# A change to a kernel

A Trainium2 kernel in raw Bass. Each change is traced through the code before it is run; then its result is given, and at the end why.

## The inputs

The reference program's inputs, by name, type and shape:

~~~text
dense_ctx: float32 [2048, 16]
ids: int32 [2048, 16]
tbl_0: float32 [1000, 256]
tbl_1: float32 [1250, 256]
tbl_2: float32 [1000, 256]
tbl_3: float32 [12500, 256]
tbl_4: float32 [1000, 256]
tbl_5: float32 [1250, 256]
tbl_6: float32 [1250, 256]
tbl_7: float32 [12500, 256]
tbl_8: float32 [1000, 256]
tbl_9: float32 [12500, 256]
tbl_10: float32 [12500, 256]
tbl_11: float32 [12500, 256]
tbl_12: float32 [1250, 256]
tbl_13: float32 [1250, 256]
tbl_14: float32 [12500, 256]
tbl_15: float32 [1250, 256]
W_top1: float32 [64, 512]
b_top1: float32 [512]
W_top2: float32 [512, 256]
b_top2: float32 [256]
W_top3: float32 [256, 1]
L0_rec_Ws: float32 [3, 16, 256]
L0_rec_bs: float32 [3, 16]
~~~

## The kernel

This version passes the check below.

~~~python
from contextlib import ExitStack
import numpy as np
import concourse.bass as bass
from concourse import mybir
F32 = mybir.dt.float32
I32 = mybir.dt.int32
U32 = mybir.dt.uint32
ALU = mybir.AluOpType
ACT = mybir.ActivationFunctionType
P = 128
NF = 16
E = 256
HALVES = 2
NL = 3
NQ = 4
QF = NF // NQ
GROUPS = 4
GR = P // GROUPS
BANK = 512
BLOCK = QF * QF * P
UNITS = ((1, 0), (2, 0), (2, 1), (3, 0), (3, 1), (3, 2))
NU = len(UNITS)
PARTS = ("u0", "u1", "u2", "sq", "u3", "u4", "u5", "i0", "i1")
PAIRS = (("u0", "u1"), ("u2", "sq"), ("u3", "u4"), ("u5",), ("i0", "i1"))
LAST_PARTS = ("u0", "u1", "u2", "sq", "u3", "i0", "u4", "i1", "u5")
LAST_PAIRS = (("u0", "u1"), ("u2", "sq"), ("u3", "u4"), ("i0", "i1"), ("u5",))
NPARTS, NPAIRS = len(PARTS), len(PAIRS)
TILES = NQ * HALVES
TBANK = {(0, 0): 2, (0, 1): 2, (1, 0): 2, (1, 1): 0, (2, 0): 1, (2, 1): 2, (3, 0): 0, (3, 1): 1}
TFORMER = {(0, 0): (2, 1), (0, 1): (0, 0), (1, 0): (0, 1), (1, 1): (3, 0),
           (2, 0): (3, 1), (2, 1): (1, 0), (3, 0): (1, 1), (3, 1): (2, 0)}
FIRST_TBANK = TBANK | {(0, 0): 0, (0, 1): 1}
FIRST_TFORMER = {(1, 1): (0, 0), (2, 0): (0, 1), (2, 1): (1, 0), (3, 0): (1, 1), (3, 1): (2, 0)}
FIRST_READ = (1, 0)
WARM = {"first": 28, "second": 22, "last": 14, "tail": 10, "end": 8}
PROD_RING = 3
INTRA = 6
VECTOR_INNER = (1,)
PIECES = 2
OP = NF // PIECES
SLICES = 4
TURN = ("feat", "mlp_a", "mlp_b", "yt", "mlp_c")
MLP_SLOTS = ("mlp_a", "mlp_b", "mlp_c")
MLP_GROUP = 4
MLP_STEPS = 7
TAIL_GROUPS = (3, 1)
LAST_OP = 4
TAIL_MOVERS = (("scalar",) * 4 + ("vector",) * 3,
               ("scalar", "vector", "scalar", "vector", "scalar", "vector", "scalar"))
TAIL_ORDER = tuple((0, i) for i in range(6)) + tuple((1, i) for i in range(4)) + ((0, 6), (1, 4), (1, 5), (1, 6))
VECTOR_SUMS = {(2, 2): 8, (1, 1): 7, (1, 2): 8}
def build(nc, tables, ids, w0t, w12t, bias0, bias12, dense, w1, b1, w2, b2, w3,
          identity, sel0, fold, y_out):
    NB = ids.shape[1] // NF
    H1, H2 = w1.shape[1], w2.shape[2]
    M1, M2 = H1 // P, H2 // P
    KH = w1.shape[0]
    ND = dense.shape[0]
    NT = NB // MLP_GROUP - 1
    LAST = NB - 1
    MC = MLP_GROUP * P
    with ExitStack() as ctx:
        def sb(name, shape, dt=F32):
            return ctx.enter_context(nc.sbuf_tensor(name, shape, dt))
        def ps(name, shape):
            return ctx.enter_context(nc.psum_tensor(name, shape, F32))
        def sem(name):
            return ctx.enter_context(nc.semaphore(name))
        x_rows = sb("x_rows", [P, 2, NF, E])
        xt = sb("xt", [P, 2, HALVES, NF, P])
        sq = sb("sq", [P, HALVES, NF * P])
        prod = sb("prod", [P, PROD_RING, HALVES, BLOCK])
        intra = sb("intra", [P, 2, HALVES, 2, INTRA * P])
        relu0 = sb("relu0", [P, 2, BANK])
        zs_sb = sb("zs_sb", [P, P])
        yt_sb = sb("yt_sb", [P, QF, P])
        z_all = sb("z_all", [P, 2, NL, NF])
        y_last = sb("y_last", [P, QF, GROUPS, 2, LAST_OP])
        outer = sb("outer", [P, PIECES, OP, NF * NF])
        feat = sb("feat", [KH, NB * P])
        h1 = sb("h1", [P, M1, MC])
        h2 = sb("h2", [P, M2, MC])
        y_row = sb("y_row", [1, MC])
        zeros = sb("zeros", [P, NF * NF])
        ids_sb = sb("ids_sb", [P, NB * NF], I32)
        w0_sb = sb("w0_sb", [P, HALVES, 2, GR])
        w12_sb = sb("w12_sb", [P, HALVES, GR])
        bias0_sb = sb("bias0_sb", [P, 1])
        bias12_sb = sb("bias12_sb", [P, 2, NF])
        ident = sb("ident", [P, P])
        sel0_sb = sb("sel0_sb", [P, 3, GR])
        fold_sb = sb("fold_sb", [P, NF])
        w1_sb = sb("w1_sb", [KH, H1])
        b1_sb = sb("b1_sb", [P, M1])
        w2_sb = sb("w2_sb", [P, M1, H2])
        b2_sb = sb("b2_sb", [P, M2])
        w3_sb = sb("w3_sb", [P, M2])
        t_ps = ps("t_ps", [P, 3, QF, P])
        z_ps = ps("z_ps", [P, 2, BANK])
        y_ps = ps("y_ps", [P, QF, GROUPS, 2, NF])
        turn_ps = ps("turn_ps", [P, BANK])
        zs_ps = ps("zs_ps", [P, BANK])
        ident_loaded = sem("ident_loaded")
        setup_loaded = sem("setup_loaded")
        ids_first = sem("ids_first")
        ids_loaded = sem("ids_loaded")
        mlp_loaded = sem("mlp_loaded")
        gathered = [[sem(f"gathered{par}{q}") for q in range(NQ)] for par in range(2)]
        transposed = sem("transposed")
        copied = sem("copied")
        squared = sem("squared")
        multiplied = sem("multiplied")
        pool_multiplied = sem("pool_multiplied")
        intra_first = sem("intra_first")
        intra_done = sem("intra_done")
        intra_shared = sem("intra_shared")
        contracted = sem("contracted")
        rectified = sem("rectified")
        summed = sem("summed")
        zs_moved = sem("zs_moved")
        folded = sem("folded")
        z0_moved = sem("z0_moved")
        z_ready = sem("z_ready")
        y_turned = sem("y_turned")
        outer_done = sem("outer_done")
        y_copied = sem("y_copied")
        pool_outer = sem("pool_outer")
        sliced = sem("sliced")
        zeroed = sem("zeroed")
        vector_summed = sem("vector_summed")
        vector_moved = sem("vector_moved")
        turn_ready = sem("turn_ready")
        turn_moved = sem("turn_moved")
        tail_ready = sem("tail_ready")
        tail_moved = sem("tail_moved")
        stored = sem("stored")
        SETUP_LOADS = 6
        MLP_LOADS = 6
        GATHER = 16 * QF
        block = ctx.enter_context(nc.Block())
        def tile(b, q, half):
            return TILES * b + HALVES * q + half
        def pairs_of(b):
            return LAST_PAIRS if b == LAST else PAIRS
        def part(b, name):
            return NPARTS * b + (LAST_PARTS if b == LAST else PARTS).index(name)
        def tbank(b, q, half):
            return (FIRST_TBANK if b == 0 else TBANK)[q, half]
        def copies(b, q, half):
            return tile(b, q, 1 - half if (b, q) == (0, FIRST_READ[0]) else half) + 1
        def weights_of(names):
            return 1 if "sq" in names else 3 - len(names) if len(names) == 1 else 0
        def pair_no(b, k):
            return NPAIRS * b + k
        def product(b, u, half):
            return HALVES * (NU * b + u) + half
        def last_unit():
            return x_rows[:, (LAST - 1) % 2, :, :].rearrange("p (h f) e -> p h (f e)", h=HALVES)
        def unit_part(m):
            return part(m // NU, f"u{m % NU}")
        def vector_sums(b, layer):
            return VECTOR_SUMS.get((NB - b, layer), 0)
        def z_count(b, layer):
            n = 2 * NF * b + NF * layer
            return n - vector_count(b, layer)
        def vector_count(b, layer):
            return sum(n for (back, at), n in VECTOR_SUMS.items() if (NB - back, at) <= (b, layer))
        def slices(b, layer):
            return SLICES if (b, layer) < (LAST - 1, 2) else 0
        def op(b):
            return LAST_OP if b == LAST else OP
        def vector_channels(b):
            return NF - LAST_OP if b == LAST else NF
        def piece(b, layer, o):
            return 2 * PIECES * b + vector_channels(b) // op(b) * (layer - 1) + o // op(b)
        def mlp_slot(frame, kind):
            t, at = divmod(frame - MLP_GROUP - 1, MLP_GROUP)
            s = MLP_SLOTS.index(kind)
            if t < 0 or frame > LAST:
                return None
            if kind == "mlp_c":
                done = t if frame == LAST else t - 1
                return (done, M1 + M2, range(M2)) if done >= 0 and (at == 0 or frame == LAST) else None
            if at < 2:
                return t, 2 * at + s, range(1)
            if frame == LAST:
                return t, M1 + s, range(M1)
            return t, M1 + at - 2, range(M1 // 2 * s, M1 // 2 * (s + 1))
        def ends_step(frame, kind):
            at = mlp_slot(frame, kind)
            return at is not None and at[2].stop in (1, M2 if at[1] == M1 + M2 else M1)
        def has_turn(frame, kind):
            if kind == "feat":
                return 0 <= frame - 2 < NB
            if kind in MLP_SLOTS:
                return ends_step(frame, kind)
            return frame < NB
        def turn(frame, kind):
            before = sum(has_turn(f, k) for f in range(frame) for k in TURN)
            return before + sum(has_turn(frame, k) for k in TURN[:TURN.index(kind)])
        def mlp_turn(t, i):
            for frame in range(NB):
                for kind in MLP_SLOTS:
                    if ends_step(frame, kind) and mlp_slot(frame, kind)[:2] == (t, i):
                        return turn(frame, kind)
        def tail_moves(g, i, engine):
            return sum(TAIL_MOVERS[at][step] == engine for at, step in TAIL_ORDER[:TAIL_ORDER.index((g, i))])
        def wait_tail_moved(waiter, g, i):
            engine = TAIL_MOVERS[g][i]
            moved = {"scalar": tail_moved, "vector": vector_moved}[engine]
            waiter.wait_ge(moved, tail_moves(g, i, engine) + 1)
        def tail_bank(g, i):
            lo, hi = tail_columns(g)
            n = hi - lo
            if i == M1 + M2:
                at = 0 if g == 0 else MC - n
                return t_ps[0:1, 2 if g == 0 else 0, :, :].rearrange("p f s -> p (f s)")[:, at:at + n]
            if g == 0 and i < 3:
                return t_ps[:, i, :, :].rearrange("p f s -> p (f s)")[:, 0:n]
            if g == 0:
                return (z_ps[:, 0, 0:n], z_ps[:, 1, 0:n], zs_ps[:, 0:n])[i - 3]
            if i < 2:
                return t_ps[:, i, :, :].rearrange("p f s -> p (f s)")[:, 0:n]
            return (z_ps[:, 0, 0:n], z_ps[:, 1, 0:n], zs_ps[:, 0:n], turn_ps[:, 0:n])[i - 2]
        def tail_columns(g):
            first = sum(TAIL_GROUPS[:g]) * P
            return first, first + TAIL_GROUPS[g] * P
        @block.sync
        def _(sp):
            sp.dma_start(ids_sb[:, 0:NF], ids[:, 0:NF]).then_inc(ids_first, 16)
            sp.dma_start(ident[:, :], identity).then_inc(ident_loaded, 16)
            sp.wait_ge(gathered[0][0], GATHER)
            sp.dma_start(ids_sb[:, NF:], ids[:, NF:]).then_inc(ids_loaded, 16)
            sp.dma_start(w0_sb[:, :, :, :], w0t).then_inc(setup_loaded, 16)
            sp.dma_start(bias0_sb[:, :], bias0).then_inc(setup_loaded, 16)
            sp.dma_start(sel0_sb[:, :, :], sel0).then_inc(setup_loaded, 16)
            sp.dma_start(w12_sb[:, :, :], w12t).then_inc(setup_loaded, 16)
            sp.dma_start(bias12_sb[:, :, :], bias12).then_inc(setup_loaded, 16)
            sp.dma_start(fold_sb[:, :], fold).then_inc(setup_loaded, 16)
            sp.wait_ge(gathered[0][NQ - 1], GATHER)
            sp.dma_start(feat[KH - ND:KH, :], dense).then_inc(mlp_loaded, 16)
            sp.dma_start(w1_sb[:, :], w1).then_inc(mlp_loaded, 16)
            sp.dma_start(b1_sb[:, :], b1).then_inc(mlp_loaded, 16)
            sp.dma_start(w2_sb[:, :, :], w2).then_inc(mlp_loaded, 16)
            sp.dma_start(b2_sb[:, :], b2).then_inc(mlp_loaded, 16)
            sp.dma_start(w3_sb[:, :], w3).then_inc(mlp_loaded, 16)
            for t in range(NT):
                sp.wait_ge(turn_moved, mlp_turn(t, MLP_STEPS - 1) + 1)
                sp.dma_start(y_out[:, t * MC:(t + 1) * MC], y_row[:, :]).then_inc(stored, 16)
            for g in range(len(TAIL_GROUPS)):
                lo, hi = tail_columns(g)
                wait_tail_moved(sp, g, MLP_STEPS - 1)
                sp.dma_start(y_out[:, NT * MC + lo:NT * MC + hi], y_row[:, lo:hi]).then_inc(stored, 16)
            sp.wait_ge(stored, 16 * (NT + len(TAIL_GROUPS)))
        @block.gpsimd
        def _(pool):
            def gather(b, first, last):
                if not b < NB:
                    return
                par = b % 2
                for f in range(first, last):
                    if b >= 2 and (f == first or f % QF == 0):
                        pool.wait_ge(transposed, tile(b - 2, f // QF, 1) + 1)
                    pool.indirect_dma_start(
                        out=x_rows[:, par, f, :], out_offset=None, in_=tables[f],
                        in_offset=bass.IndirectOffsetOnAxis(ap=ids_sb[:, NF * b + f:NF * b + f + 1].bitcast(U32), axis=0),
                    ).then_inc(gathered[par][f // QF], 16)
            def inner_pairs(b, pair, apart):
                pool.wait_ge(copied, tile(b, 2 * pair + 1, 1) + 1)
                pool.wait_ge(contracted, part(b - 1, f"i{pair}") + 1)
                x = xt[:, b % 2, :, 2 * pair * QF:(2 * pair + 2) * QF, :].rearrange("p h (q i) s -> p h q (i s)", i=QF)
                q = 1 if pair == 0 and b in VECTOR_INNER else 0
                for d in apart:
                    at = sum(QF - nearer for nearer in range(1, d)) * P
                    n = (QF - d) * P
                    pool.tensor_tensor(intra[:, pair, :, q:, at:at + n], x[:, :, q:, 0:n],
                                       x[:, :, q:, d * P:d * P + n], ALU.mult).then_inc(intra_done, 1)
            def multiply_last_unit(half):
                q, r = UNITS[NU - 1]
                pool.wait_ge(copied, tile(LAST, q, half) + 1)
                pool.wait_ge(transposed, tile(LAST - 1, NQ - 1, 1) + 1)
                pool.tensor_tensor(
                    last_unit()[:, half, :].rearrange("p (f g s) -> p f g s", f=QF, g=QF),
                    xt[:, LAST % 2, half, q * QF:(q + 1) * QF, :].unsqueeze(2).to_broadcast([P, QF, QF, P]),
                    xt[:, LAST % 2, half, r * QF:(r + 1) * QF, :].unsqueeze(1).to_broadcast([P, QF, QF, P]),
                    ALU.mult).then_inc(pool_multiplied, 1)
            def outer_last(layer):
                if layer == 1:
                    pool.wait_ge(y_copied, 1)
                    pool.wait_ge(z0_moved, NB)
                pool.wait_ge(z_ready, z_count(LAST, layer - 1))
                pool.wait_ge(vector_summed, vector_count(LAST, layer - 1))
                o = NF - LAST_OP
                y = y_last[:, :, :, layer - 1, :].rearrange("p f c o -> p o (f c)")
                pool.tensor_tensor(
                    outer[:, o // OP, o % OP:o % OP + LAST_OP, :].rearrange("p o (f g) -> p o f g", f=NF),
                    y.unsqueeze(3).to_broadcast([P, LAST_OP, NF, NF]),
                    z_all[:, LAST % 2, layer - 1, :].unsqueeze(1).unsqueeze(1).to_broadcast([P, LAST_OP, NF, NF]),
                    ALU.mult).then_inc(pool_outer, 1)
            pool.wait_ge(ids_first, 16)
            gather(0, 0, NF)
            pool.wait_ge(ids_loaded, 16)
            gather(1, 0, NF)
            gather(2, 0, QF)
            for b in range(1, NB):
                inner_pairs(b, 0, (1,))
                gather(b + 1, QF, 2 * QF)
                inner_pairs(b, 0, (2, 3))
                gather(b + 1, 2 * QF, 3 * QF)
                inner_pairs(b, 1, (1,))
                gather(b + 1, 3 * QF, NF)
                inner_pairs(b, 1, (2, 3))
                gather(b + 2, 0, QF)
            multiply_last_unit(0)
            multiply_last_unit(1)
            outer_last(1)
            outer_last(2)
        @block.vector
        def _(dve):
            def multiply(b, u):
                q, r = UNITS[u]
                par = b % 2
                m = NU * b + u
                for half in range(HALVES):
                    if (b, q, half) == (0, *FIRST_READ):
                        dve.wait_ge(transposed, tile(b, q, half) + 1)
                    else:
                        dve.wait_ge(copied, copies(b, q, half))
                    if half == 0 and m >= PROD_RING:
                        dve.wait_ge(contracted, unit_part(m - PROD_RING) + 1)
                    dve.tensor_tensor(
                        prod[:, m % PROD_RING, half, :].rearrange("p (f g s) -> p f g s", f=QF, g=QF),
                        t_ps[:, tbank(b, q, half), :, :].unsqueeze(2).to_broadcast([P, QF, QF, P]),
                        xt[:, par, half, r * QF:(r + 1) * QF, :].unsqueeze(1).to_broadcast([P, QF, QF, P]),
                        ALU.mult).then_inc(multiplied, 1)
            def inner_pairs_first(q):
                dve.wait_ge(copied, tile(0, q, 1) + 1)
                x = xt[:, 0, :, q * QF:(q + 1) * QF, :].rearrange("p h i s -> p h (i s)")
                at = 0
                for d in (1, 2, 3):
                    n = (QF - d) * P
                    dve.tensor_tensor(intra[:, q // 2, :, q % 2, at:at + n], x[:, :, 0:n], x[:, :, d * P:d * P + n],
                                      ALU.mult).then_inc(intra_first, 1)
                    at += n
            def inner_pairs_shared(b):
                if b not in VECTOR_INNER:
                    return
                dve.wait_ge(copied, tile(b, 0, 1) + 1)
                dve.wait_ge(contracted, part(b - 1, "i0") + 1)
                x = xt[:, b % 2, :, 0:QF, :].rearrange("p h i s -> p h (i s)")
                at = 0
                for d in (1, 2, 3):
                    n = (QF - d) * P
                    dve.tensor_tensor(intra[:, 0, :, 0, at:at + n], x[:, :, 0:n], x[:, :, d * P:d * P + n],
                                      ALU.mult).then_inc(intra_shared, 1)
                    at += n
            def outer_piece(b, layer, o):
                if not 0 <= b < NB:
                    return
                n = op(b)
                m = NF - slices(b, layer)
                if m < NF:
                    dve.wait_ge(sliced, SLICES * (2 * b + layer))
                else:
                    if layer == 1:
                        dve.wait_ge(z0_moved, b + 1)
                        dve.wait_ge(y_turned, b + 1)
                        if b == LAST:
                            dve.wait_ge(y_copied, 1)
                    dve.wait_ge(z_ready, z_count(b, layer - 1))
                    dve.wait_ge(vector_summed, vector_count(b, layer - 1))
                y = y_ps[:, :, :, layer - 1, o:o + n].rearrange("p f c o -> p o (f c)")
                dve.tensor_tensor(
                    outer[:, o // OP, o % OP:o % OP + n, :].rearrange("p o (f g) -> p o f g", f=NF)[:, :, :, 0:m],
                    y.unsqueeze(3).to_broadcast([P, n, NF, m]),
                    z_all[:, b % 2, layer - 1, 0:m].unsqueeze(1).unsqueeze(1).to_broadcast([P, n, NF, m]),
                    ALU.mult).then_inc(outer_done, 1)
            def outer_pieces(b, layer):
                for o in range(0, vector_channels(b), op(b)):
                    outer_piece(b, layer, o)
            def vector_sum(b, layer, first, last):
                dve.wait_ge(zeroed, 1)
                for o in range(first, last):
                    if o < vector_channels(b):
                        dve.wait_ge(outer_done, piece(b, layer, o) + 1)
                    else:
                        dve.wait_ge(pool_outer, layer)
                    dve.scalar_tensor_tensor(
                        outer[:, o // OP, o % OP, :], outer[:, o // OP, o % OP, :],
                        bias12_sb[:, layer - 1, o:o + 1], zeros[:, :], ALU.add, ALU.max,
                        accum_out=z_all[:, b % 2, layer, o:o + 1]).then_inc(vector_summed, 1)
            def tail_vector_move(g, i):
                lo, hi = tail_columns(g)
                src = tail_bank(g, i)
                dve.wait_ge(tail_ready, TAIL_ORDER.index((g, i)) + 1)
                if i == M1 + M2:
                    dve.wait_ge(stored, 16 * NT)
                    dve.tensor_copy(y_row[:, lo:hi], src).then_inc(vector_moved, 1)
                    return
                out, bias = (h1[:, i, lo:hi], b1_sb[:, i:i + 1]) if i < M1 else (h2[:, i - M1, lo:hi], b2_sb[:, i - M1:i - M1 + 1])
                dve.tensor_scalar(out, src, bias, 0.0, ALU.add, ALU.max).then_inc(vector_moved, 1)
            dve.memset(zeros[:, :], 0.0).then_inc(zeroed, 1)
            for frame in range(LAST):
                b = frame
                if b == 0:
                    inner_pairs_first(0)
                multiply(b, 0)
                if b == 0:
                    inner_pairs_first(1)
                multiply(b, 1)
                multiply(b, 2)
                if b == 0:
                    inner_pairs_first(2)
                outer_pieces(b - 1, 1)
                multiply(b, 3)
                multiply(b, 4)
                multiply(b, 5)
                if b == 0:
                    inner_pairs_first(3)
                inner_pairs_shared(b)
                outer_pieces(b - 1, 2)
            multiply(LAST, 0)
            multiply(LAST, 1)
            multiply(LAST, 2)
            multiply(LAST, 3)
            outer_pieces(LAST - 1, 1)
            multiply(LAST, 4)
            outer_pieces(LAST - 1, 2)
            vector_sum(LAST - 1, 2, 8, 16)
            outer_pieces(LAST, 1)
            vector_sum(LAST, 1, 9, 16)
            outer_pieces(LAST, 2)
            vector_sum(LAST, 2, 8, 16)
            tail_vector_move(0, 4)
            tail_vector_move(0, 5)
            tail_vector_move(1, 1)
            tail_vector_move(1, 3)
            tail_vector_move(0, 6)
            tail_vector_move(1, 5)
        @block.scalar
        def _(act):
            def copy_tile(b, q, half):
                if not b < NB:
                    return
                act.wait_ge(transposed, tile(b, q, half) + 1)
                if (b, q, half) == (0, *FIRST_READ):
                    act.wait_ge(multiplied, product(b, 0, half) + 1)
                if (q, half) == (0, 0) and b >= 2:
                    act.wait_ge(multiplied, product(b - 1, 0, 0))
                    act.wait_ge(turn_ready, turn(b - 2, "yt") + 1)
                    if b == 2:
                        act.wait_ge(intra_first, 3 * NQ)
                    else:
                        act.wait_ge(intra_done, INTRA * (b - 2))
                    if b - 2 in VECTOR_INNER:
                        act.wait_ge(intra_shared, 3 * (VECTOR_INNER.index(b - 2) + 1))
                act.activation(xt[:, b % 2, half, q * QF:(q + 1) * QF, :], t_ps[:, tbank(b, q, half), :, :],
                               ACT.Copy).then_inc(copied, 1)
            def square(b, half):
                if half == 0:
                    act.wait_ge(copied, tile(b, 3, 1) + 1)
                    if b > 0:
                        act.wait_ge(contracted, part(b - 1, "sq") + 1)
                act.activation(sq[:, half, :], xt[:, b % 2, half, :, :].rearrange("p f s -> p (f s)"),
                               ACT.Square).then_inc(squared, 1)
            def rectify(b, k):
                if not 0 <= b < NB:
                    return
                m = pair_no(b, k)
                act.wait_ge(contracted, part(b, pairs_of(b)[k][-1]) + 1)
                if m >= 2:
                    act.wait_ge(summed, m - 1)
                n = INTRA * 2 // GROUPS * P if pairs_of(b)[k][0] == "i0" else BANK
                act.activation(relu0[:, m % 2, 0:n], z_ps[:, m % 2, 0:n], ACT.Relu,
                               bias=bias0_sb[:, :]).then_inc(rectified, 1)
            def move_zs(b):
                if not 0 <= b < NB:
                    return
                act.wait_ge(summed, pair_no(b, NPAIRS - 1) + 1)
                act.activation(zs_sb[:, :], zs_ps[:, 0:P], ACT.Copy).then_inc(zs_moved, 1)
            def move_z0(b):
                if not 0 <= b < NB:
                    return
                act.wait_ge(folded, b + 1)
                act.activation(z_all[:, b % 2, 0, :], zs_ps[:, P:P + NF], ACT.Copy).then_inc(z0_moved, 1)
            def move_yt(b):
                if not b < NB:
                    return
                act.wait_ge(turn_ready, turn(b, "yt") + 1)
                act.activation(yt_sb[:, :, :].rearrange("p f s -> p (f s)"), turn_ps[:, :],
                               ACT.Copy).then_inc(turn_moved, 1)
            def slice_outer(b, layer):
                if b < 0 or slices(b, layer) == 0:
                    return
                if layer == 1:
                    act.wait_ge(z0_moved, b + 1)
                    act.wait_ge(y_turned, b + 1)
                if layer == 2 or b > 0:
                    act.wait_ge(z_ready, z_count(b, layer - 1))
                y = y_ps[:, :, :, layer - 1, :].rearrange("p f c o -> p o (f c)")
                out = outer[:, :, :, :].rearrange("p k i (f g) -> p (k i) f g", f=NF)
                for g in range(NF - SLICES, NF):
                    act.activation(out[:, :, :, g], y, ACT.Copy,
                                   scale=z_all[:, b % 2, layer - 1, g:g + 1]).then_inc(sliced, 1)
            def sum_outer(b, layer, first, last):
                if not 0 <= b < NB:
                    return
                for o in range(first, min(last, NF - vector_sums(b, layer))):
                    if o == first or o % op(b) == 0:
                        act.wait_ge(outer_done, piece(b, layer, o) + 1)
                    act.activation(outer[:, o // OP, o % OP, :], outer[:, o // OP, o % OP, :], ACT.Relu,
                                   bias=bias12_sb[:, layer - 1, o:o + 1],
                                   accum_out=z_all[:, b % 2, layer, o:o + 1]).then_inc(z_ready, 1)
            def move_feat(b):
                if not 0 <= b < NB:
                    return
                act.wait_ge(turn_ready, turn(b + 2, "feat") + 1)
                act.activation(feat[0:NL * NF, b * P:(b + 1) * P], turn_ps[0:NL * NF, 0:P],
                               ACT.Copy).then_inc(turn_moved, 1)
            def copy_y_last():
                act.wait_ge(y_turned, NB)
                act.activation(y_last[:, :, :, :, :], y_ps[:, :, :, :, NF - LAST_OP:NF], ACT.Copy).then_inc(y_copied, 1)
            def mlp_move(t, i):
                act.wait_ge(turn_ready, mlp_turn(t, i) + 1)
                if t == 0 and i == 0:
                    act.wait_ge(mlp_loaded, 16 * MLP_LOADS)
                if i < M1:
                    act.activation(h1[:, i, :], turn_ps[:, :], ACT.Relu,
                                   bias=b1_sb[:, i:i + 1]).then_inc(turn_moved, 1)
                elif i < M1 + M2:
                    act.activation(h2[:, i - M1, :], turn_ps[:, :], ACT.Relu,
                                   bias=b2_sb[:, i - M1:i - M1 + 1]).then_inc(turn_moved, 1)
                else:
                    if t > 0:
                        act.wait_ge(stored, 16 * t)
                    act.activation(y_row[:, :], turn_ps[0:1, :], ACT.Copy).then_inc(turn_moved, 1)
            def tail_move(g, i):
                lo, hi = tail_columns(g)
                src = tail_bank(g, i)
                act.wait_ge(tail_ready, TAIL_ORDER.index((g, i)) + 1)
                if i < M1:
                    act.activation(h1[:, i, lo:hi], src, ACT.Relu,
                                   bias=b1_sb[:, i:i + 1]).then_inc(tail_moved, 1)
                elif i < M1 + M2:
                    act.activation(h2[:, i - M1, lo:hi], src, ACT.Relu,
                                   bias=b2_sb[:, i - M1:i - M1 + 1]).then_inc(tail_moved, 1)
                else:
                    act.activation(y_row[:, lo:hi], src, ACT.Copy).then_inc(tail_moved, 1)
            def mlp_in(frame, kind):
                if ends_step(frame, kind):
                    mlp_move(*mlp_slot(frame, kind)[:2])
            for q, half in ((0, 0), (0, 1), (1, 1), (1, 0), (2, 0)):
                copy_tile(0, q, half)
            act.wait_ge(setup_loaded, 16 * SETUP_LOADS)
            for frame in range(LAST):
                b = frame
                sum_outer(b - 2, 2, OP // 2, OP)
                copy_tile(b, 2, 1)
                rectify(b - 1, 4)
                sum_outer(b - 2, 2, OP, OP + OP // 2)
                move_zs(b - 1)
                sum_outer(b - 2, 2, OP + OP // 2, NF)
                move_z0(b - 1)
                copy_tile(b, 3, 0)
                slice_outer(b - 1, 1)
                copy_tile(b, 3, 1)
                rectify(b, 0)
                move_feat(b - 2)
                square(b, 0)
                square(b, 1)
                mlp_in(frame, "mlp_a")
                sum_outer(b - 1, 1, 0, OP // 2)
                copy_tile(b + 1, 0, 0)
                sum_outer(b - 1, 1, OP // 2, OP)
                mlp_in(frame, "mlp_b")
                sum_outer(b - 1, 1, OP, OP + OP // 2)
                sum_outer(b - 1, 1, OP + OP // 2, NF)
                copy_tile(b + 1, 0, 1)
                slice_outer(b - 1, 2)
                rectify(b, 1)
                rectify(b, 2)
                copy_tile(b + 1, 1, 0)
                copy_tile(b + 1, 1, 1)
                move_yt(b)
                sum_outer(b - 1, 2, 0, OP // 2)
                rectify(b, 3)
                mlp_in(frame, "mlp_c")
                copy_tile(b + 1, 2, 0)
            sum_outer(LAST - 2, 2, 4, 8)
            copy_tile(LAST, 2, 1)
            sum_outer(LAST - 2, 2, 8, 12)
            rectify(LAST - 1, 4)
            sum_outer(LAST - 2, 2, 12, 16)
            copy_tile(LAST, 3, 0)
            move_zs(LAST - 1)
            move_feat(LAST - 2)
            rectify(LAST, 0)
            copy_tile(LAST, 3, 1)
            move_z0(LAST - 1)
            square(LAST, 0)
            square(LAST, 1)
            slice_outer(LAST - 1, 1)
            mlp_in(LAST, "mlp_a")
            rectify(LAST, 1)
            sum_outer(LAST - 1, 1, 0, 4)
            sum_outer(LAST - 1, 1, 4, 8)
            sum_outer(LAST - 1, 1, 8, 12)
            sum_outer(LAST - 1, 1, 12, 16)
            mlp_in(LAST, "mlp_b")
            rectify(LAST, 2)
            rectify(LAST, 3)
            sum_outer(LAST - 1, 2, 0, 4)
            rectify(LAST, 4)
            move_yt(LAST)
            move_zs(LAST)
            sum_outer(LAST - 1, 2, 4, 8)
            copy_y_last()
            move_z0(LAST)
            mlp_in(LAST, "mlp_c")
            move_feat(LAST - 1)
            sum_outer(LAST, 1, 0, 2)
            sum_outer(LAST, 1, 2, 4)
            sum_outer(LAST, 1, 4, 6)
            sum_outer(LAST, 1, 6, 8)
            tail_move(0, 0)
            sum_outer(LAST, 1, 8, 10)
            tail_move(0, 1)
            tail_move(0, 2)
            tail_move(0, 3)
            sum_outer(LAST, 2, 0, 2)
            sum_outer(LAST, 2, 2, 4)
            sum_outer(LAST, 2, 4, 6)
            sum_outer(LAST, 2, 6, 8)
            move_feat(LAST)
            tail_move(1, 0)
            tail_move(1, 2)
            tail_move(1, 4)
            tail_move(1, 6)
        @block.tensor
        def _(pe):
            def transpose_tile(b, q, half):
                if not b < NB:
                    return
                par = b % 2
                if half == 0:
                    pe.wait_ge(gathered[par][q], GATHER * (b // 2 + 1))
                fq, fhalf = FIRST_TFORMER.get((q, half), (NQ, 0)) if b == 0 else TFORMER[q, half]
                fb = b if (fq, fhalf) < (q, half) else b - 1
                if fb >= 0:
                    pe.wait_ge(copied, copies(fb, fq, fhalf))
                    if fq > 0:
                        pe.wait_ge(multiplied, product(fb, UNITS.index((fq, fq - 1)), fhalf) + 1)
                for i in range(QF):
                    mm = pe.transpose(t_ps[:, tbank(b, q, half), i, :],
                                      x_rows[:, par, q * QF + i, half * P:(half + 1) * P], ident[:, :])
                mm.then_inc(transposed, 1)
            def contract(b, name):
                if not 0 <= b < NB:
                    return
                pairs = pairs_of(b)
                k = next(i for i, names in enumerate(pairs) if name in names)
                slot = pairs[k].index(name)
                m = pair_no(b, k)
                if slot == 0 and m >= 2:
                    pe.wait_ge(rectified, m - 1)
                if name[0] == "i":
                    pair = int(name[1])
                    if b == 0:
                        pe.wait_ge(intra_first, 3 * 2 * (pair + 1))
                    else:
                        pe.wait_ge(intra_done, INTRA * (b - 1) + 3 * (pair + 1))
                    if pair == 0 and b in VECTOR_INNER:
                        pe.wait_ge(intra_shared, 3 * (VECTOR_INNER.index(b) + 1))
                    src = intra[:, pair, :, :, :].rearrange("p h q n -> p h (q n)")
                elif name == "sq":
                    pe.wait_ge(squared, HALVES * (b + 1))
                    src = sq
                elif (b, name) == (LAST, f"u{NU - 1}"):
                    pe.wait_ge(pool_multiplied, 1)
                    src = last_unit()
                else:
                    u = int(name[1])
                    pe.wait_ge(multiplied, product(b, u, 1) + 1)
                    src = prod[:, (NU * b + u) % PROD_RING, :, :]
                n = src.shape[2] // GROUPS
                for half in range(HALVES):
                    if half == 1 and (b, name) == (LAST, f"u{NU - 1}"):
                        pe.wait_ge(pool_multiplied, HALVES)
                    for j in range(GROUPS):
                        mm = pe.matmul(z_ps[j * GR:(j + 1) * GR, m % 2, 0:n], w0_sb[:, half, slot, :],
                                       src[:, half, j * n:(j + 1) * n],
                                       start=(slot == 0 and half == 0),
                                       stop=(slot == len(pairs[k]) - 1 and half == HALVES - 1))
                mm.then_inc(contracted, 1)
            def sum_pairs(b, k):
                if not 0 <= b < NB:
                    return
                m = pair_no(b, k)
                pe.wait_ge(rectified, m + 1)
                if k == 0 and b > 0:
                    pe.wait_ge(z0_moved, b)
                n = INTRA * 2 // GROUPS if pairs_of(b)[k][0] == "i0" else GROUPS
                for c in range(n):
                    mm = pe.matmul(zs_ps[c * GR:(c + 1) * GR, 0:P], sel0_sb[:, weights_of(pairs_of(b)[k]), :],
                                   relu0[:, m % 2, c * P:(c + 1) * P],
                                   start=(k == 0), stop=(k == NPAIRS - 1), skip_group_check=True)
                mm.then_inc(summed, 1)
            def fold_z0(b):
                if not 0 <= b < NB:
                    return
                pe.wait_ge(zs_moved, b + 1)
                pe.matmul(zs_ps[:, P:P + NF], zs_sb[:, :], fold_sb[:, :], start=True, stop=True).then_inc(folded, 1)
            def form_yt(b):
                if not b < NB:
                    return
                pe.wait_ge(turn_moved, turn(b, "yt"))
                pe.wait_ge(copied, tile(b, 3, 1) + 1)
                for half in range(HALVES):
                    for c in range(GROUPS):
                        mm = pe.matmul(turn_ps[c * GR:(c + 1) * GR, :], w12_sb[:, half, :],
                                       xt[:, b % 2, half, c * QF:(c + 1) * QF, :],
                                       start=(half == 0), stop=(half == HALVES - 1))
                mm.then_inc(turn_ready, 1)
            def turn_y(b):
                if not 0 <= b < NB:
                    return
                pe.wait_ge(turn_moved, turn(b, "yt") + 1)
                if b > 0:
                    pe.wait_ge(outer_done, piece(b - 1, 2, NF - 1) + 1)
                for f in range(QF):
                    mm = pe.transpose(y_ps[:, f, :, :, :].rearrange("p c l o -> p (c l o)"), yt_sb[:, f, :],
                                      ident[:, :])
                mm.then_inc(y_turned, 1)
            def form_feat(b):
                if not 0 <= b < NB:
                    return
                pe.wait_ge(turn_moved, turn(b + 2, "feat"))
                pe.wait_ge(z_ready, z_count(b, 2))
                if vector_sums(b, 2) > 0:
                    pe.wait_ge(vector_summed, vector_count(b, 2))
                pe.transpose(turn_ps[0:NL * NF, 0:P], z_all[:, b % 2, :, :].rearrange("p l o -> p (l o)"),
                             ident[:, :]).then_inc(turn_ready, 1)
            def mlp(t, i, ks):
                pe.wait_ge(turn_moved, mlp_turn(t, i))
                if t == 0 and i == 0:
                    pe.wait_ge(mlp_loaded, 16 * MLP_LOADS)
                if i < M1:
                    mm = pe.matmul(turn_ps[:, :], w1_sb[:, i * P:(i + 1) * P], feat[:, t * MC:(t + 1) * MC],
                                   start=True, stop=True)
                elif i < M1 + M2:
                    for k in ks:
                        mm = pe.matmul(turn_ps[:, :], w2_sb[:, k, (i - M1) * P:(i - M1 + 1) * P], h1[:, k, :],
                                       start=(k == 0), stop=(k == M1 - 1))
                else:
                    for k in range(M2):
                        mm = pe.matmul(turn_ps[0:1, :], w3_sb[:, k:k + 1], h2[:, k, :],
                                       start=(k == 0), stop=(k == M2 - 1))
                if i in (M1, M1 + 1) and ks.stop < M1:
                    return
                mm.then_inc(turn_ready, 1)
            def tail_h1(g, i):
                lo, hi = tail_columns(g)
                if i == 0:
                    pe.wait_ge(turn_moved, turn(LAST + 1 + g, "feat") + 1)
                if g == 0 and i == 0:
                    pe.wait_ge(multiplied, product(LAST, NU - 1, 0))
                    pe.wait_ge(rectified, pair_no(LAST, NPAIRS - 1) + 1)
                if g == 1 and i == M1 - 1:
                    wait_tail_moved(pe, 0, M1)
                pe.matmul(tail_bank(g, i), w1_sb[:, i * P:(i + 1) * P], feat[:, NT * MC + lo:NT * MC + hi],
                          start=True, stop=True).then_inc(tail_ready, 1)
            def tail_h2(g, k):
                lo, hi = tail_columns(g)
                wait_tail_moved(pe, g, k)
                if k == 0:
                    if g == 0:
                        pe.wait_ge(z0_moved, LAST + 1)
                    else:
                        wait_tail_moved(pe, 0, M1 + 1)
                for m in range(M2):
                    mm = pe.matmul(tail_bank(g, M1 + m), w2_sb[:, k, m * P:(m + 1) * P], h1[:, k, lo:hi],
                                   start=(k == 0), stop=(k == M1 - 1))
                    if k == M1 - 1:
                        mm.then_inc(tail_ready, 1)
            def tail_y(g):
                lo, hi = tail_columns(g)
                for k in range(M2):
                    wait_tail_moved(pe, g, M1 + k)
                    mm = pe.matmul(tail_bank(g, M1 + M2), w3_sb[:, k:k + 1], h2[:, k, lo:hi],
                                   start=(k == 0), stop=(k == M2 - 1))
                mm.then_inc(tail_ready, 1)
            def mlp_in(frame, kind):
                at = mlp_slot(frame, kind)
                if at is not None:
                    mlp(*at)
            def keep_warm(when):
                out = t_ps[:, 0, 0, :] if when == "last" else turn_ps[:, 0:P] if when == "end" else zs_ps[:, 0:P]
                for _ in range(WARM[when]):
                    pe.transpose(out, ident[:, :], ident[:, :])
            pe.wait_ge(ident_loaded, 16)
            keep_warm("first")
            transpose_tile(0, 0, 0)
            transpose_tile(0, 0, 1)
            keep_warm("second")
            transpose_tile(0, 1, 0)
            transpose_tile(0, 1, 1)
            transpose_tile(0, 2, 0)
            pe.wait_ge(setup_loaded, 16 * SETUP_LOADS)
            for frame in range(LAST):
                b = frame
                transpose_tile(b, 2, 1)
                contract(b - 1, "i1")
                contract(b, "u0")
                sum_pairs(b - 1, 4)
                transpose_tile(b, 3, 0)
                turn_y(b - 1)
                fold_z0(b - 1)
                contract(b, "u1")
                form_feat(b - 2)
                transpose_tile(b, 3, 1)
                contract(b, "u2")
                mlp_in(frame, "mlp_a")
                transpose_tile(b + 1, 0, 0)
                mlp_in(frame, "mlp_b")
                contract(b, "sq")
                transpose_tile(b + 1, 0, 1)
                contract(b, "u3")
                form_yt(b)
                contract(b, "u4")
                transpose_tile(b + 1, 1, 0)
                transpose_tile(b + 1, 1, 1)
                sum_pairs(b, 0)
                sum_pairs(b, 1)
                contract(b, "u5")
                contract(b, "i0")
                mlp_in(frame, "mlp_c")
                transpose_tile(b + 1, 2, 0)
                sum_pairs(b, 2)
                sum_pairs(b, 3)
            turn_y(LAST - 1)
            transpose_tile(LAST, 2, 1)
            transpose_tile(LAST, 3, 0)
            contract(LAST - 1, "i1")
            contract(LAST, "u0")
            sum_pairs(LAST - 1, 4)
            contract(LAST, "u1")
            form_feat(LAST - 2)
            fold_z0(LAST - 1)
            transpose_tile(LAST, 3, 1)
            mlp_in(LAST, "mlp_a")
            contract(LAST, "u2")
            contract(LAST, "sq")
            contract(LAST, "u3")
            contract(LAST, "i0")
            mlp_in(LAST, "mlp_b")
            sum_pairs(LAST, 0)
            sum_pairs(LAST, 1)
            contract(LAST, "u4")
            contract(LAST, "i1")
            contract(LAST, "u5")
            sum_pairs(LAST, 2)
            form_yt(LAST)
            sum_pairs(LAST, 3)
            keep_warm("last")
            sum_pairs(LAST, 4)
            fold_z0(LAST)
            turn_y(LAST)
            mlp_in(LAST, "mlp_c")
            form_feat(LAST - 1)
            keep_warm("tail")
            tail_h1(0, 0)
            tail_h1(0, 1)
            tail_h1(0, 2)
            tail_h1(0, 3)
            tail_h2(0, 0)
            tail_h2(0, 1)
            tail_h2(0, 2)
            tail_h2(0, 3)
            keep_warm("end")
            form_feat(LAST)
            tail_h1(1, 0)
            tail_h1(1, 1)
            tail_h1(1, 2)
            tail_h1(1, 3)
            tail_y(0)
            tail_h2(1, 0)
            tail_h2(1, 1)
            tail_h2(1, 2)
            tail_h2(1, 3)
            tail_y(1)
def kernel(**inputs):
    import concourse.bacc as bacc
    from concourse.bass_utils import run_bass_kernel_spmd as run
    a = {k: np.asarray(v) for k, v in inputs.items()}
    n = a["ids"].shape[0]
    nb = n // P
    ws = a["L0_rec_Ws"]
    bs = a["L0_rec_bs"]
    kh = a["W_top1"].shape[0]
    w0t = np.zeros((P, HALVES, 2, 2, NF), np.float32)
    bias0 = np.zeros((GROUPS, 2, NF), np.float32)
    bias0[:] = bs[0]
    bias12 = np.zeros((P, 2, NF), np.float32)
    bias12[:] = bs[1:]
    sel0 = np.zeros((GROUPS, 2, NF, 3, GR), np.float32)
    fold = np.zeros((GROUPS, 2, NF, NF), np.float32)
    for u in range(2):
        w0t[:, :, u, u, :] = ws[0].T.reshape(HALVES, P, NF).transpose(1, 0, 2)
    for o in range(NF):
        sel0[:, 0, o, :, o] = 2.0
        sel0[:, 1, o, 0, o] = 2.0
        sel0[:, 1, o, 1, o] = 1.0
        fold[:, 0, o, o] = 1.0
    arrays = {f"tbl_{f}": a[f"tbl_{f}"] for f in range(NF)}
    arrays |= {
        "ids": a["ids"].reshape(nb, P, NF).transpose(1, 0, 2).reshape(P, nb * NF),
        "w0t": w0t.reshape(P, HALVES, 2, GR),
        "w12t": ws[1:].transpose(2, 0, 1).reshape(HALVES, P, GR).transpose(1, 0, 2),
        "bias0": bias0.reshape(P, 1),
        "bias12": bias12,
        "dense": a["dense_ctx"].T,
        "w1": a["W_top1"],
        "b1": a["b_top1"].reshape(-1, P).T,
        "w2": a["W_top2"].reshape(-1, P, a["W_top2"].shape[1]).transpose(1, 0, 2),
        "b2": a["b_top2"].reshape(-1, P).T,
        "w3": a["W_top3"].reshape(-1, P).T,
        "identity": np.eye(P, dtype=np.float32),
        "sel0": sel0.reshape(P, 3, GR),
        "fold": fold.reshape(P, NF),
    }
    arrays = {k: np.ascontiguousarray(v) for k, v in arrays.items()}
    nc = bacc.Bacc("TRN2", target_bir_lowering=False, num_devices=1)
    args = [nc.dram_tensor(f"in_{k}", v.shape, mybir.dt.from_np(v.dtype), kind="ExternalInput").ap()
            for k, v in arrays.items()]
    out = nc.dram_tensor("out_y", (1, n), F32, kind="ExternalOutput").ap()
    build(nc, args[:NF], *args[NF:], out)
    r = run(nc, [{f"in_{k}": v for k, v in arrays.items()}], core_ids=[0])
    return r.results[0]["out_y"].reshape(n, 1)
~~~

## The check

Each version is built for the chip and then run in the instruction-level simulator with its race detector on. The run must end, and the outputs must be finite and agree with the reference within bounds. A version can fail by a data race, a semaphore race, a deadlock, NaN or inf, wrong values, a read of memory that it has not written, or a refusal by the build. The simulator fills memory that was never written with NaN and refuses most reads of bytes that still belong to an earlier tile.

## Change 1, to the kernel above

~~~diff
--- before.py
+++ after.py
@@ -32,7 +32,7 @@
 FIRST_TBANK = TBANK | {(0, 0): 0, (0, 1): 1}
 FIRST_TFORMER = {(1, 1): (0, 0), (2, 0): (0, 1), (2, 1): (1, 0), (3, 0): (1, 1), (3, 1): (2, 0)}
 FIRST_READ = (1, 0)
-WARM = {"first": 28, "second": 22, "last": 14, "tail": 10, "end": 8}
+WARM = {"first": 28, "second": 22, "last": 4, "tail": 10, "end": 8}
 PROD_RING = 3
 INTRA = 6
 VECTOR_INNER = (1,)
@@ -47,8 +47,8 @@
 LAST_OP = 4
 TAIL_MOVERS = (("scalar",) * 4 + ("vector",) * 3,
                ("scalar", "vector", "scalar", "vector", "scalar", "vector", "scalar"))
-TAIL_ORDER = tuple((0, i) for i in range(6)) + tuple((1, i) for i in range(4)) + ((0, 6), (1, 4), (1, 5), (1, 6))
-VECTOR_SUMS = {(2, 2): 8, (1, 1): 7, (1, 2): 8}
+TAIL_ORDER = tuple((0, i) for i in range(6)) + tuple((1, i) for i in range(4)) + ((1, 4), (1, 5), (0, 6), (1, 6))
+VECTOR_SUMS = {(2, 2): 8, (1, 1): 7, (1, 2): 7}
 def build(nc, tables, ids, w0t, w12t, bias0, bias12, dense, w1, b1, w2, b2, w3,
           identity, sel0, fold, y_out):
     NB = ids.shape[1] // NF
@@ -248,10 +248,9 @@
                 sp.wait_ge(turn_moved, mlp_turn(t, MLP_STEPS - 1) + 1)
                 sp.dma_start(y_out[:, t * MC:(t + 1) * MC], y_row[:, :]).then_inc(stored, 16)
             for g in range(len(TAIL_GROUPS)):
-                lo, hi = tail_columns(g)
                 wait_tail_moved(sp, g, MLP_STEPS - 1)
-                sp.dma_start(y_out[:, NT * MC + lo:NT * MC + hi], y_row[:, lo:hi]).then_inc(stored, 16)
-            sp.wait_ge(stored, 16 * (NT + len(TAIL_GROUPS)))
+            sp.dma_start(y_out[:, NT * MC:], y_row[:, :]).then_inc(stored, 16)
+            sp.wait_ge(stored, 16 * (NT + 1))
         @block.gpsimd
         def _(pool):
             def gather(b, first, last):
@@ -430,13 +429,13 @@
             outer_pieces(LAST, 1)
             vector_sum(LAST, 1, 9, 16)
             outer_pieces(LAST, 2)
-            vector_sum(LAST, 2, 8, 16)
+            vector_sum(LAST, 2, 9, 16)
             tail_vector_move(0, 4)
             tail_vector_move(0, 5)
             tail_vector_move(1, 1)
             tail_vector_move(1, 3)
+            tail_vector_move(1, 5)
             tail_vector_move(0, 6)
-            tail_vector_move(1, 5)
         @block.scalar
         def _(act):
             def copy_tile(b, q, half):
@@ -609,13 +608,13 @@
             mlp_in(LAST, "mlp_b")
             rectify(LAST, 2)
             rectify(LAST, 3)
+            rectify(LAST, 4)
             sum_outer(LAST - 1, 2, 0, 4)
-            rectify(LAST, 4)
+            move_zs(LAST)
             move_yt(LAST)
-            move_zs(LAST)
-            sum_outer(LAST - 1, 2, 4, 8)
             copy_y_last()
             move_z0(LAST)
+            sum_outer(LAST - 1, 2, 4, 8)
             mlp_in(LAST, "mlp_c")
             move_feat(LAST - 1)
             sum_outer(LAST, 1, 0, 2)
@@ -631,6 +630,7 @@
             sum_outer(LAST, 2, 2, 4)
             sum_outer(LAST, 2, 4, 6)
             sum_outer(LAST, 2, 6, 8)
+            sum_outer(LAST, 2, 8, 10)
             move_feat(LAST)
             tail_move(1, 0)
             tail_move(1, 2)
@@ -859,10 +859,10 @@
             contract(LAST, "i1")
             contract(LAST, "u5")
             sum_pairs(LAST, 2)
+            sum_pairs(LAST, 3)
             form_yt(LAST)
-            sum_pairs(LAST, 3)
+            sum_pairs(LAST, 4)
             keep_warm("last")
-            sum_pairs(LAST, 4)
             fold_z0(LAST)
             turn_y(LAST)
             mlp_in(LAST, "mlp_c")
@@ -882,11 +882,11 @@
             tail_h1(1, 1)
             tail_h1(1, 2)
             tail_h1(1, 3)
-            tail_y(0)
             tail_h2(1, 0)
             tail_h2(1, 1)
             tail_h2(1, 2)
             tail_h2(1, 3)
+            tail_y(0)
             tail_y(1)
 def kernel(**inputs):
     import concourse.bacc as bacc
~~~

### Trace

1. The diff, hunk by hunk.
 - `WARM["last"]` goes from 14 to 4: fewer warm transposes into `t_ps` bank 0.
 - `TAIL_ORDER` now ends (1,4),(1,5),(0,6),(1,6): the counts for `tail_ready`, `tail_moved`, `vector_moved`.
 - `VECTOR_SUMS[(1, 2)]` goes from 8 to 7: `z_ready` and `vector_summed` counts.
 - Sync: the two tail stores become one store of all of `y_row`; `stored` ends at 16*(NT+1).
 - Vector: `vector_sum(LAST, 2, 9, 16)`; `tail_vector_move(1, 5)` now precedes `(0, 6)`.
 - Scalar: `rectify(LAST, 4)`, `move_zs`, `copy_y_last` and `move_z0` move earlier; `sum_outer(LAST, 2, 8, 10)` is added.
 - Tensor: `sum_pairs(LAST, 3)` comes before `form_yt`, `sum_pairs(LAST, 4)` before `keep_warm("last")`; `tail_y(0)` comes after `tail_h2(1, *)`.

2. Warm transposes. They write `t_ps[:, 0, 0, :]`. The last readers of bank 0 in batch LAST are u0 half 1, u3 half 0 and u4 half 0 on Vector, and the Scalar copies of (1,1) and (3,0). `contract(LAST, "u4")` waited for `multiplied` through product(LAST,4,1)+1, and `form_yt` waited for `copied` through tile (3,1). Both precede the transposes on the tensor queue, so bank 0 is free.

3. The sum split. For layer 2 of LAST, Scalar takes `min(last, NF - 7)`, that is 0..8; the added call runs o=8 alone. It waits for piece 4·LAST+3+2, plus one. Vector takes 9..15. Nothing is summed twice or omitted. `vector_count(LAST, 2)` = 8+7+7 = 22, matching the Vector calls 8, 7, 7; `z_count(LAST, 2)` = 32·LAST+32−22 = 32·LAST+10. Scalar has 32·LAST−8 before LAST, then 9+9, which gives 32·LAST+10. `form_feat(LAST)` can be met and waits for both counts.

4. Does the Scalar/Tensor reordering deadlock? `rectify(LAST, 4)` needs u5 contracted and `summed` past pair 2. The tensor queue issues u5, then `sum_pairs` 2, 3, `form_yt`, 4. `form_yt` needs `turn_moved` through mlp_b, whose Scalar move is earlier. `sum_pairs` 4 needs only `rectify` 4. `sum_outer(LAST - 1, 2, 0, 4)`, before `move_zs`, needs a Vector outer piece fed by layer 1 sums already issued. Then `move_zs` gets `summed`, `move_yt` gets `turn_ready`, and `turn_y` gets that move and `outer_done`. `copy_y_last` gets `y_turned`. No cycle.

5. Does `move_z0(LAST)` ahead of `sum_outer(LAST - 1, 2, 4, 8)` overwrite a live value? It writes parity LAST%2, layer 0, while those sums use the other parity. The last user of its parity, `form_feat(LAST - 2)`, sits before `fold_z0(LAST)` on the tensor queue, and `move_z0` waits for `folded`. `fold_z0` itself waits for `zs_moved`, so bank `zs_ps` is not written while Scalar reads it. Vector's `outer_pieces(LAST, 1)` still waits for `z_ready` 32·LAST−8, so `outer` is not overwritten before the delayed sums.

6. Tail counts. Vector's movers in `TAIL_ORDER`: (0,4)=1, (0,5)=2, (1,1)=3, (1,3)=4, (1,5)=5, (0,6)=6, the same order as its program. Scalar's: (0,0..3)=1..4, (1,0)=5, (1,2)=6, (1,4)=7, (1,6)=8, also matching. Tensor increments `tail_ready` 11 and 12 in `tail_h2(1, 3)`, 13 in `tail_y(0)`, 14 in `tail_y(1)`. No wait is unreachable.

7. Tail banks. `tail_y(0)` writes `t_ps` bank 2, last read by move (0,2), which `tail_h2(0, 2)` waited for; no group 1 step uses bank 2. (1,4) uses `zs_ps`, guarded by the (0,5) wait in `tail_h2(1, 0)`. (1,5) uses `turn_ps`, guarded by the feat wait in `tail_h1(1, 0)`. (1,6) uses bank 0 after (1,0) moved. No bank conflict arises.

8. The merged store. `y_out[:, NT * MC:]` holds NB·P−NT·512 = 512 columns when NB is a multiple of 4, the size of `y_row`. Sync waits `vector_moved` 6 and `tail_moved` 8 first, so both slices are written before this store. The final wait of 16*(NT+1) counts NT+1 stores.

9. What protects `y_row` from the previous store? Sync's store for t = NT−1 reads all 512 columns of `y_row`, and its end is known only from `stored` reaching 16·NT. The waits on that value before the tail are few. Scalar's `mlp_move` waits `16 * t`, at most 16·(NT−1). `tail_vector_move(0, 6)` has `dve.wait_ge(stored, 16 * NT)`. `tail_move(1, 6)` on Scalar writes `y_row[:, 384:512]` with no `stored` wait, only `tail_ready` ≥ 14.

10. Was that write covered through another engine? `tail_y(1)` waits for (1,5). In the old program Vector ran (0,6), with its `stored` wait, and then (1,5). So (1,5) implied the store had landed, and `tail_ready` 14 carried that to Scalar. Now (1,5) is Vector's fifth move and (0,6) the sixth; Tensor waits for `vector_moved` ≥ 5 only. `tail_y(0)` precedes `tail_y(1)` on Tensor, but it does not wait for the move (0,6). Only Sync waits for 6, and nothing from Sync reaches Scalar afterwards. The path is gone.

11. Could something else close it? `turn_moved` orders the start of the store after its data, not its end. The Trainium skill's DMA page says that the landed data is known by the full completion increment, and no instruction ahead of Scalar's (1,6) holds that increment. Is NT at least 1? `mlp_loaded` is waited for only in the mlp steps with t = 0, and with NT = 0 none would run, leaving the tail's weights unguarded; so a store for NT−1 exists in the passing kernel. At frame LAST that mlp_c is t = NT−1, so this store is issued in the last frame.

12. Weighing. Counts, banks and progress hold. One fault remains: the DMA read of `y_row[384:512]` by store NT−1 against Scalar's (1,6) write, unordered on every schedule. In time the store probably ends much earlier, so values would likely be right, but a detector working on ordering should report it. The forecast is a data race on `y_row`.

Verdict before the run: it fails with a data race (chance of passing: 8 in 100).

### Result

The version failed with a data race.

~~~text
RaceCondition: Single-core race (core 0)
WRITE(y_row) without proper synchronization with prior op READ(y_row) that updates stored to 48, but this WRITE only waited on stored >= 32. The prior op is SDMA packets on HWDGE queue of SP (qSPDynamicHW) engines 0 (#17 on engine 0).
Prior Instruction I-74 :  SP DMACopy wait:S[turn_moved]>=51 out=[dt.float32@out_y_set+1024:[[512, 1], [1, 512]]] in=[dt.float32@y_row_set:[[512, 1], [1, 512]]] queue=qSPDynamicHW mode=Copy oob_is_err=True cce_op=AluOpType.bypass single_packet=False ant_dge_precooked=True  update:S[stored]+=16
Current Instruction I-3422 : ACT Activation wait:S[tail_ready]>=14 out=[dt.float32@y_row_set+384:[[512, 1], [1, 128]]] in=[dt.float32@t_ps_set+384:[[1536, 1], [1, 128]], 0, 1, 0] func=ActivationFunctionType.Copy  update:S[tail_moved]++1
~~~

## Trying a fix

Steps 9 to 11 found it: I-74 is the store for t = 2, taking `stored` to 48, and I-3422 is `tail_move(1, 6)`, holding only 32. Scalar must itself wait for 16 * NT = 48; this keeps the new tail order.

~~~diff
--- before.py
+++ after.py
@@ -545,4 +545,5 @@
                                    bias=b2_sb[:, i - M1:i - M1 + 1]).then_inc(tail_moved, 1)
                 else:
+                    act.wait_ge(stored, 16 * NT)
                     act.activation(y_row[:, lo:hi], src, ACT.Copy).then_inc(tail_moved, 1)
             def mlp_in(frame, kind):
~~~

Scalar's write of `y_row[:, 384:512]` now follows the full completion of the store for t = 2. That store depends on a `turn_moved` increment that Scalar makes earlier, so no cycle arises. The merged store waits for `tail_moved` 8, so its increment of `stored` comes after the new wait. No count or space changes. The remaining risk is a fault that the race report hid, in the merged store or the last moves; both appear ordered. Chance of passing: 95 in 100.

The patched version passed the check.

The run confirms that the added wait orders Scalar's write after the store for t = 2, and that the merged store and the last moves raise no further report; the patched version was not run on a chip. The patch cures the fault. It gives up only the overlap of that store with Scalar's last move, and keeps the whole change. The wait need not be Scalar's own, as the try says: a wait on Tensor for move (0,6) before `tail_y(1)` would also carry the order to Scalar, through `tail_ready`; that form was not run.

## Why change 1 failed

The deciding rule is in the Trainium skill's DMA page: only the full completion increment shows that a DMA has finished. Before the change, Vector's move (0,6) waited for it, and move (1,5), `tail_y(1)` and `tail_ready` carried that order to Scalar. The order is absent on a chip too, where a late store could send the tail's values in place of some of t = 2's last 128 outputs. The work between makes that unlikely; not run.

The trace in hindsight. The forecast was right, and its cause is the one reported. Step 10 decided it by following the lost path from (0,6) to Scalar, and step 9 had already found the largest Scalar wait. Recounted with NB = 16: `z_count(LAST, 2)` is 490, `vector_count(LAST, 2)` 22, Vector's moves 1 to 6, Scalar's 1 to 8, `tail_ready` 14. The result settles step 11's question about NT, which is 3. The patched version differs from the failing one only by the wait and passed, so the check found nothing else in the regrouped sums and PSUM banks.

To carry over. When two instructions on one engine swap places, check which waits the earlier one carried for other engines through the later one's increment. Here each engine that writes `y_row` again needs a path from the full `stored` count.
